# A change to a kernel

A Trainium2 kernel in raw Bass. Each change is traced through the code before it is run; then its result is given, and at the end why.

## The inputs

From the reference program:

~~~python
kernel_name = 'mk_perceiver_d1_seqx_r8_7da994'
~~~

The reference program's inputs, by name, type and shape:

~~~text
x: float32 [64, 32, 256]
ctx_512: float32 [64, 257, 64]
L0_xattn_Wq: float32 [2048, 256]
L0_xattn_w_kc_q: float32 [16, 128, 192]
L0_xattn_w_kc_kv: float32 [16, 128, 64]
L0_xattn_W_qr: float32 [16, 192, 64]
L0_xattn_W_kr: float32 [16, 64, 64]
L0_xattn_Wo: float32 [256, 2048]
L0_attn_q_w: float32 [2048, 256]
L0_attn_kr_w: float32 [256, 256]
L0_attn_down_w: float32 [256, 256]
L0_attn_upk_w: float32 [256, 256]
L0_attn_upv_w: float32 [512, 256]
L0_attn_o_w: float32 [256, 2048]
L0_ffn_w_gate: float32 [1024, 256]
L0_ffn_w_up: float32 [1024, 256]
L0_ffn_w_down: float32 [256, 1024]
~~~

## The kernel

This version passes the check below. Parts that the changes do not touch are left out, as marked.

~~~python
from contextlib import ExitStack
import concourse.bass as bass
from concourse import mybir
F32 = mybir.dt.float32
I32 = mybir.dt.int32
F32R = mybir.dt.float32r
ALU = mybir.AluOpType
ACT = mybir.ActivationFunctionType
AX = mybir.AxisListType
P = 128
D = 256
KD = D // P
NTOK = 64 * 32
NT = NTOK // P
BT = P // 32
EPS = 1e-5
NEWTON = 3
LN_STEPS = 4 + 2 * NEWTON
XP = 8
CH = 3
L = 257
LC = L // P
SG = 8
SC_PAIRS = 16
SU = 4
BD_ACT = 2
HC = 8
FT = 256
NF = NTOK // FT
def at_least(eng, sem, value):
    if not isinstance(value, int) or value > 0:
        eng.wait_ge(sem, value)
def is_tile(t, n):
    return isinstance(t, int) and t == n
def wait_alone(eng, sem, value, tick):
    eng.wait_ge(sem, value)
    eng.sem_inc(tick, 1)
def perceiver(nc, a, out):
    ctx = ExitStack()
    with ctx:
        ARENA, RARENA, XARENA = 37840, 15360, 8192
        arena = ctx.enter_context(nc.sbuf_tensor("arena", [P, ARENA], F32))
        with nc.sbuf_tensor("xarena", [P, XARENA], F32) as xarena:
            pass
        rarena = ctx.enter_context(nc.sbuf_tensor("rarena", [P, RARENA], F32R))
        ps = ctx.enter_context(nc.psum_tensor("ps", [P, 8, 512], F32))
        def shaped(v, shape):
            if len(shape) == 2:
                v = v.rearrange("p (a b) -> p a b", a=shape[0])
            if len(shape) == 3:
                v = v.rearrange("p (a b c) -> p a b c", a=shape[0], b=shape[1])
            if len(shape) == 4:
                v = v.rearrange("p (a b c d) -> p a b c d", a=shape[0], b=shape[1], c=shape[2])
            return v
        top, rtop, xtop = [0], [0], [0]
        def words(shape):
            n = 1
            for w in shape:
                n *= w
            return n
        def carve(*shape):
            start = top[0]
            top[0] += words(shape)
            assert top[0] <= ARENA, top[0]
            return shaped(arena[:, start:top[0]], shape)
        def xcarve(*shape):
            start = xtop[0]
            xtop[0] += words(shape)
            assert xtop[0] <= XARENA, xtop[0]
            return shaped(xarena[:, start:xtop[0]], shape)
        def rcarve(*shape):
            start = rtop[0]
            rtop[0] += words(shape)
            assert rtop[0] <= RARENA, rtop[0]
            return shaped(rarena[:, start:rtop[0]], shape)
        ident = carve(P)
# ... lines 77 to 85 left out
        SCOS = carve(CH * P)
        SSIN = carve(CH * P)
        MASK = carve(32)
        EVEN = carve(2)
        WK = carve(KD, SU, P)
        WV = carve(KD, 512)
        a0 = top[0]
        A = carve(KD, XP, CH * P)
        o0 = top[0]
        SM = carve(XP, CH, P)
        W2 = carve(XP, D)
        XCOS = carve(CH, 32)
        XSIN = carve(CH, 32)
        KCOS = carve(2, L)
        NCOS = carve(LC + 2, 2 * 64)
        raw0 = top[0]
        top[0] = a0
        WQS = carve(KD, SG, 2 * P)
        rF0 = carve(2, HC * P)
        rD = rF0.rearrange("p a b -> p (a b)").rearrange("p (h d) -> p h d", h=HC)
        top[0] = o0
        WOS = carve(SC_PAIRS, D)
        top[0] = raw0
        RING = 3
        PAIR = 2 * D + CH * P + CH * P + P + 2 * 64 + 2 * D
        ring = carve(RING, PAIR)
        rdown = carve(KD, D)
        rupk = carve(KD, D)
        rupv = carve(KD, 512)
        rkrw = carve(KD, SG, 2 * 16)
        m1 = carve(2, CH * P)
        m2 = carve(2, CH * P)
        rsp = carve(2, P)
        top[0] = raw0
        kraw = carve(2, 2, L)
        assert top[0] <= raw0 + PAIR
        at = carve(2, 2, L)
        nmax = carve(2, 2)
        rsum = carve(2, 2)
        rinv = carve(2, 2)
        aT = carve(2, 2, LC * P)
        aTlast = carve(2, P)
        rwide = carve(4, P)
        assert top[0] <= raw0 + 2 * PAIR
        top[0] = raw0 + 2 * PAIR
        nraw = carve(2, LC + 2, 2 * 64)
        kvn = carve(BT, LC + 2, 64)
        KT = xcarve(BT, L)
        xq = xcarve(2, 2, BT, P)
        top[0] = raw0
# ... lines 136 to 153 left out
        WD = rcarve(2, HC, D)
        WGU = rcarve(2, KD, 2, HC * P)
        hF = rcarve(2, KD, 2 * FT)
        hT = rcarve(2, 2, FT)
        def QB(i):
            return ps[:, i, 0:CH * P]
        def SC(t, p):
            return ps[:, 0:2, 0:L] if is_tile(t, NT - 1) and p % 2 else ps[:, 2:4, 0:L]
        TR = ps[:, 4:6, 0:(LC + 1) * P]
        QT = ps[:, 6, :]
        CX = ps[:, 7, 0:P]
        RB = ps[:, 7, P:2 * P]
        def LNT(bank):
            return ps[:, bank, 256:512].rearrange("p (k t) -> p k t", k=KD)
        SCS = ps[:, 2:4, 0:2 * P]
        TRS = ps[:, 4, 0:2 * P]
        AVS = ps[:, 5, :]
        VPS = ps[:, 6, :]
        OPS = ps[:, 7, 0:D]
        GU = ps[:, 0:2, :]
        def DN(odd):
            return ps[:, 2:4, 0:D] if odd else ps[:, 4:6, 0:D]
        def sem(name):
            return ctx.enter_context(nc.semaphore(name))
        ld_x = [sem("ld_x0"), sem("ld_x1")]
        ld_tab = sem("ld_tab")
# ... lines 180 to 183 left out
        ld_kv = [sem(f"ld_kv{i}") for i in range(2)]
# ... lines 185 to 189 left out
        lnT_evac = sem("lnT_evac")
        lnF_lo = sem("lnF_lo")
        wf_hi = sem("wf_hi")
        wf_lo = sem("wf_lo")
        h_hi = sem("h_hi")
        h_sum = sem("h_sum")
        fold_done = sem("fold_done")
        fold_evac = sem("fold_evac")
        kz_roped = sem("kz_roped")
        kv_mul = sem("kv_mul")
        kv_roped = sem("kv_roped")
        qb_done = sem("qb_done")
        rope_mul = sem("rope_mul")
        rope_added = sem("rope_added")
        qt_done = sem("qt_done")
        q_ready = sem("q_ready")
        sc_done = sem("sc_done")
        mx_ready = sem("mx_ready")
        exp_done = sem("exp_done")
# ... lines 209 to 213 left out
        av_done = sem("av_done")
# ... lines 215 to 248 left out
        op_done = sem("op_done")
        op_evac = sem("op_evac")
# ... lines 251 to 254 left out
        NFOLD = 4 * XP + 2 * KD
        FB = 4
        def fold_out(k, width):
            return ps[:, 2 + k % FB, 0:width]
        def raw(p):
            at, out = 0, []
            for n in (2 * D, CH * P, CH * P, P, 2 * 64, 2 * D):
                out.append(ring[:, p % RING, at:at + n])
                at += n
            return out
        def q_part(q, p, par):
            pp = (p + 7) % 8
            return q[:, 1 - par if p else par, pp // 4, :, 32 * (pp % 4):32 * (pp % 4) + 32]
        def x_tiles(eng, step):
            for p in range(XP):
                step(0, p, True, True, False, 0)
            with eng.Fori(0, NT // 2 - 1) as h:
                for par in (1, 0):
                    for p in range(XP):
                        step(2 * h + 2 - par, p, True, True, True, par)
            for p in range(XP):
                step(NT - 1, p, False, True, True, 1)
# ... lines 277 to 306 left out
        def _(sp):
            xt = a["x"].rearrange("b s d -> (b s) d").rearrange("(t p) d -> p t d", p=P)
            sp.dma_start(ring[:, 0], a["pairs"][0]).then_inc(ld_w[0], 16)
            sp.dma_start(ident, a["ident"]).then_inc(ld_x[0], 16)
            sp.dma_start(xres[:, 0:NT // 2], xt[:, 0:NT // 2]).then_inc(ld_x[0], 16)
            sp.dma_start(ring[:, 1], a["pairs"][1]).then_inc(ld_w[1], 16)
            sp.dma_start(xres[:, NT // 2:], xt[:, NT // 2:]).then_inc(ld_x[1], 16)
            sp.dma_start(XCOS, a["xcos"]).then_inc(ld_tab, 16)
            sp.dma_start(XSIN, a["xsin"]).then_inc(ld_tab, 16)
            sp.dma_start(KCOS, a["kcos"]).then_inc(ld_tab, 16)
            sp.dma_start(NCOS, a["ncos"]).then_inc(ld_tab, 16)
            for p in range(2, RING):
                sp.dma_start(ring[:, p], a["pairs"][p]).then_inc(ld_w[p], 16)
            for p in range(RING, XP):
                sp.wait_ge(fold_done, 4 * (p - RING + 1))
                sp.dma_start(ring[:, p % RING], a["pairs"][p]).then_inc(ld_w[p], 16)
                if p == RING:
                    sp.dma_start(rdown, a["down"]).then_inc(ld_v, 16)
                    sp.dma_start(rupv, a["upv"]).then_inc(ld_v, 16)
                    sp.dma_start(rupk, a["upk"]).then_inc(ld_k, 16)
                    sp.dma_start(rkrw, a["krw"]).then_inc(ld_k, 16)
            sp.dma_start(SCOS, a["scos"]).then_inc(ld_s2, 16)
            sp.dma_start(SSIN, a["ssin"]).then_inc(ld_s2, 16)
            sp.dma_start(MASK, a["mask"]).then_inc(ld_s2, 16)
            sp.dma_start(EVEN, a["even"]).then_inc(ld_s2, 16)
            sp.wait_ge(fold_done, 4 * (XP - 1))
            def load_kv(b, i, roped):
                at_least(sp, kv_roped, roped)
                at_least(sp, kz_roped, roped)
                sp.dma_start(kraw[:, i], a["kvT"][bass.ds(b, 1)].rearrange("o p a l -> (o p) a l")).then_inc(ld_kv[i], 16)
                sp.dma_start(nraw[:, i], a["kvn"][bass.ds(b, 1)].rearrange("o p c d -> (o p) c d")).then_inc(ld_kv[i], 16)
            load_kv(0, 0, 0)
            load_kv(1, 1, 0)
            with sp.Fori(1, 32) as j:
                load_kv(2 * j, 0, 2 * j - 1)
                load_kv(2 * j + 1, 1, 2 * j)
            sp.wait_ge(qb_done, XP * NT)
            sp.dma_start(WQS, a["qS"]).then_inc(ld_s, 16)
            sp.dma_start(rF[0], a["gu"][:, 0]).then_inc(ld_f, 16)
            sp.wait_ge(op_done, NT)
            sp.dma_start(WOS, a["oS"]).then_inc(ld_o, 16)
            sp.dma_start(rF[1], a["gu"][:, 1]).then_inc(ld_f, 16)
            sp.wait_ge(wf_lo, 2)
            sp.dma_start(rD, a["wd"]).then_inc(ld_d, 16)
            ot = out.rearrange("b s d -> (b s) d").rearrange("(t p) d -> p t d", p=P)
            def store(t, done):
                sp.wait_ge(fresid_done, done)
                sp.dma_start(ot[:, bass.ds(2 * t, 2)], xres[:, bass.ds(2 * t, 2)]).then_inc(ld_out, 16)
            with sp.Fori(0, NF) as t:
                store(t, 2 * t + 2)
            sp.wait_ge(ld_out, 16 * NF)
        @block.gpsimd
        def _(pool):
            def rope_transposed(i, loaded):
                pool.wait_ge(ld_kv[i], loaded)
                nc.gpsimd.tensor_tensor(kraw[:, i], kraw[:, i], KCOS, ALU.mult).then_inc(kv_mul, 1)
            def rope_rows(slot, i, batch):
                nc.gpsimd.tensor_tensor(nraw[:, i], nraw[:, i], NCOS, ALU.mult).then_inc(rows_mul, 1)
                pool.wait_ge(rows_mul, batch + 1)
                nc.gpsimd.tensor_tensor(kvn[:, slot], nraw[:, i, :, 0:64], nraw[:, i, :, 64:128],
                                        ALU.add).then_inc(kv_roped, 1)
            def step(t, p, has_q, has_a, has_prev, par):
                n = 8 * t + p
                i = p % 2
                def add_products():
                    if has_q:
                        pool.wait_ge(rope_mul, n + 9)
                        nc.gpsimd.tensor_tensor(m1[:, i], m1[:, i], m2[:, i], ALU.add).then_inc(rope_added, 1)
                if p:
                    add_products()
                if has_a:
                    wait_alone(pool, ri_ready, n + 1, pool_tick)
                    nc.gpsimd.tensor_copy(rwide[:, p % 4].rearrange("p (e d) -> p e d", e=2),
                                          rinv[:, i].unsqueeze(2).to_broadcast([P, 2, 64])).then_inc(rwide_ready, 1)
                if not p:
                    add_products()
                if has_a and p % 2 and (p < 4 or has_q):
                    rope_transposed((p // 2) % 2, 64 * t + (64 if p < 4 else 96))
                if (p == 0 and has_a and has_prev) or (p in (2, 4) and has_a) or (p == 6 and has_a and has_q):
                    slot = (p // 2 + 1) % 4
                    if has_prev or p == 6:
                        pool.wait_ge(av_done, n - 4)
                    rope_rows(slot, slot % 2, 4 * t + p // 2 + 1)
            for p in range(XP - 1):
                step(-1, p, True, False, False, 1)
            pool.wait_ge(fold_done, 4 * (XP - 1))
            pool.wait_ge(ld_tab, 64)
            for b in range(2):
                rope_transposed(b, 32)
                if b == 0:
                    step(-1, XP - 1, True, False, False, 1)
                rope_rows(b, b, b)
            x_tiles(pool, step)
            pool.wait_ge(av_done, XP * NT)
            nc.gpsimd.memset(kz, 0.0)
            nc.gpsimd.memset(bd, 0.0).then_inc(bd_zero, 1)
            def s_step(t, q, cur, prev):
                u = SU * t + q
                i = q % 2
                def add(g):
                    pool.wait_ge(srope_mul, 2 * u + g + 1)
                    a1 = r1[:, g, 0:2 * P].rearrange("p (c b s) -> p c b s", c=2, b=BT)
                    a2 = r2[:, g, 0:2 * P].rearrange("p (c b s) -> p c b s", c=2, b=BT)
                    if g == 0:
                        nc.gpsimd.tensor_tensor(rk[:, i], r1[:, 0, 2 * P:], r2[:, 0, 2 * P:], ALU.add)
                    nc.gpsimd.tensor_tensor(rq[:, i, g].rearrange("p (b c s) -> p c b s", b=BT, c=2), a1, a2,
                                            ALU.add).then_inc(srope_added, 1)
                softmax = (q and cur) or (not q and prev)
                w = sm[:, 1 - i].rearrange("p (g t) -> p g t", g=8)
                if cur:
                    add(0)
                if softmax:
                    pool.wait_ge(smax_ready, u)
                    nc.gpsimd.tensor_tensor(w, w, smax[:, 1 - i].unsqueeze(2).to_broadcast([P, 8, 32]),
                                            ALU.subtract).then_inc(sshifted, 1)
                if cur:
                    add(1)
                if softmax:
                    pool.wait_ge(srcp_ready, u)
                    nc.gpsimd.tensor_tensor(w, w, srcp[:, 1 - i].unsqueeze(2).to_broadcast([P, 8, 32]),
                                            ALU.mult).then_inc(sweights_ready, 1)
            s_tiles(pool, step, s_step)
            def f_step(t, j, cur, prev, after, odd):
                n = HC * t + j
                if cur:
                    if not isinstance(n, int) or n > 1:
                        wait_alone(pool, down_done, n - 1, pool_tick)
                    wait_alone(pool, h_sum, n + 1, pool_tick)
                    nc.gpsimd.tensor_copy(hT[:, j % 2, 0], hid[:, j % 2]).then_inc(h_hi, 1)
            f_tiles(pool, s_step, f_step)
        @block.scalar
        def _(act):
            def lnT_out(count, t, bank=6):
                wait_alone(act, lnT_done, count, act_tick)
                nc.scalar.copy(hnT[:, :, bass.ds(t * P, P)], LNT(bank)).then_inc(lnT_evac, 1)
            def lnF_out(count, t, half, bank=6):
                wait_alone(act, lnT_done, count, act_tick)
                nc.scalar.copy(hF[:, 0, :, bass.ds(t % 2 * FT + half * P, P)], LNT(bank)).then_inc(lnT_evac, 1)
            def step(t, p, has_q, has_a, has_prev, par):
                n = 8 * t + p
                i = p % 2
                def take_queries():
                    if (p and has_q) or (not p and has_a):
                        act.wait_ge(qt_done, n + 8)
                        nc.scalar.copy(q_part(xq, p, par), QT[:, 0:P].rearrange("p (b s) -> p b s", b=BT)).then_inc(q_ready, 1)
                if has_a:
                    act.wait_ge(mx_ready, n + 1)
                    at_least(act, tr_done, n - 1)
                    for e in range(2):
                        nc.scalar.activation(at[:, i, e], SC(t, p)[:, e], ACT.Exp, bias=nmax[:, i, e:e + 1],
                                             accum_out=rsum[:, i, e:e + 1]).then_inc(exp_done, 1)
                if not p:
                    take_queries()
                if (p and has_a) or (not p and has_prev):
                    act.wait_ge(tr_done, n)
                    at_least(act, av_done, n - 2)
                    nc.scalar.copy(aT[:, 1 - i], TR[:, :, 0:LC * P])
                    nc.scalar.copy(aTlast[0:2, 1 - i], TR[0:2, 0, LC * P:]).then_inc(tr_evac, 1)
                if p == 6 and has_a and has_prev:
                    lnT_out(t + NT, t - 1, 5)
                if p:
                    take_queries()
                if (p >= 2 and has_a) or (p < 2 and has_prev):
                    act.wait_ge(av_done, n - 1)
                    at_least(act, cx_evac, n - 3)
                    nc.scalar.copy(rsp[:, i], RB).then_inc(rb_evac, 1)
            k = 0
            for p in range(XP):
                for kc in range(KD):
                    act.wait_ge(fold_done, k + 1)
                    nc.scalar.copy(A[:, kc, p, :], fold_out(k, CH * P)).then_inc(fold_evac, 1)
                    k += 1
                    if p and kc == 1:
                        lnT_out(2 * p - 1, 2 * p - 2, 7)
                act.wait_ge(fold_done, k + 1)
                nc.scalar.copy(SM[:, p].rearrange("p c m -> p (c m)"), fold_out(k, CH * P)).then_inc(fold_evac, 1)
                k += 1
                act.wait_ge(fold_done, k + 1)
                nc.scalar.copy(W2[:, p], fold_out(k, D)).then_inc(fold_evac, 1)
                k += 1
                if p:
# ... lines 488 to 490 left out
            for kc in range(KD):
# ... lines 492 to 495 left out
                for g in range(2):
                    nc.scalar.copy(w[:, :, :, g, 0:16], rotated[:, :, g])
                    last = nc.scalar.copy(w[:, :, :, g, 16:32], folded[:, :, g])
                last.then_inc(fold_evac, 1)
                k += 1
                lnT_out(NT - 1 + kc, NT - 2 + kc, 7)
            step(-1, XP - 1, True, False, False, 1)
            for kc in range(KD):
                act.wait_ge(fold_done, k + 1)
                nc.scalar.copy(WV[:, kc], fold_out(k, 512)).then_inc(fold_evac, 1)
                k += 1
            x_tiles(act, step)
            act.wait_ge(ld_s2, 64)
            def s_step(t, q, cur, prev):
                u = SU * t + q
                i = q % 2
                if q == 1 and cur:
                    if prev:
                        wait_alone(act, v_done, t, act_tick)
                    nc.scalar.copy(hs, hnT[:, :, bass.ds(t * P, P)]).then_inc(tile_copied, 1)
                if (q >= 3 and cur) or (q < 3 and prev):
                    act.wait_ge(sav_done, u - 2)
                    at_least(act, sproj_done, u - 3)
                    for g in range(2):
                        src = AVS[:, g * 256:(g + 1) * 256].rearrange("p (b c s) -> p b c s", b=BT, c=2)
                        dst = ctxS[:, 1 - i, 2 * g:2 * g + 2].rearrange("p c (b s) -> p b c s", b=BT)
                        last = nc.scalar.copy(dst, src)
                    last.then_inc(sctx_evac, 1)
                if cur:
                    act.wait_ge(srope_added, 2 * u + 1)
                    at_least(act, sscore_done, u - 1)
                    for g in range(2):
                        nc.scalar.mul(kz[:, i, g, g * P:(g + 1) * P], rk[:, i], EVEN[:, g:g + 1])
                        for half in range(2):
                            mine = slice(64 * half + 32 * g, 64 * half + 32 * g + 32)
                            other = slice(64 * half + 32 * (1 - g), 64 * half + 32 * (1 - g) + 32)
                            last = nc.scalar.copy(kz[other, i, g, (1 - g) * P:(2 - g) * P], rk[mine, i])
                    last.then_inc(keys_masked, 1)
                if (q and cur) or (not q and prev):
                    act.wait_ge(sshifted, u)
                    nc.scalar.activation(sm[:, 1 - i], sm[:, 1 - i], ACT.Exp).then_inc(sexp_done, 1)
                if (q >= 2 and cur) or (q < 2 and prev):
                    if cur and not prev and q == 2:
                        act.wait_ge(bd_zero, 1)
                    act.wait_ge(strans_done, u - 1)
                    at_least(act, sav_done, u - 3)
                    for b in range(BD_ACT):
                        last = nc.scalar.copy(bd[32 * b:32 * b + 32, i, :, 64 * b:64 * b + 64],
                                              TRS[32 * b:32 * b + 32].rearrange("p (g c) -> p g c", g=4))
                    last.then_inc(bd_act, 1)
                if q == 2 and cur:
                    act.wait_ge(v_done, t + 1)
                    at_least(act, sav_done, SU * t)
                    nc.scalar.copy(v, VPS).then_inc(v_evac, 1)
                if cur and not prev and q == 3:
                    lnT_out(2 * NT, NT - 1, 7)
                if is_tile(t, NT - 1):
                    if q == 0:
                        act.wait_ge(ld_f, 32)
                    nc.scalar.copy(WGU[:, 0, q // 2, q % 2], rF[q // 2][:, q % 2]).then_inc(wf_hi, 1)
                if not cur and q == 0:
                    for k in range(2):
                        lnF_out(2 * NT + 1 + k, 0, k, k)
                if not cur and q == 1:
                    act.wait_ge(ld_d, 16)
                    nc.scalar.copy(WD[:, 0], rD).then_inc(wf_hi, 1)
            s_tiles(act, step, s_step)
            def f_step(t, j, cur, prev, after, odd):
                n = HC * t + j
                if cur:
                    act.wait_ge(gu_done, n + 1)
                    at_least(act, h_sum, n - 1)
                    nc.scalar.activation(sil[:, j % 2], GU[:, j % 2, 0:FT], ACT.Silu).then_inc(silu_done, 1)
                if after and j in (4, 6):
                    lnF_out(2 * NT + 2 * t + 3 + j // 6, t + 1, j // 6)
            f_tiles(act, s_step, f_step)
        @block.tensor
        def _(pe):
            def product(o, w, x, first=True, last=True):
                n = len(w)
                for j, ((wh, wl), (xh, xl)) in enumerate(zip(w, x)):
                    nc.tensor.matmul(o, wh, xh, start=first and j == 0, stop=False)
                    nc.tensor.matmul(o, wh, xl, start=False, stop=False)
                    ins = nc.tensor.matmul(o, wl, xh, start=False, stop=last and j == n - 1)
                return ins
            def fold_bank(i):
                at_least(pe, fold_evac, i - FB + 1)
            def ln_transposes(count, half, bank=6):
                pe.wait_ge(hn_ready, count)
                for kc in range(KD):
                    last = nc.tensor.transpose(LNT(bank)[:, kc], hn[:, half, kc * P:(kc + 1) * P], ident)
                last.then_inc(lnT_done, 1)
            def step(t, p, has_q, has_a, has_prev, par):
                n = 8 * t + p
                i = p % 2
                if has_a:
                    pe.wait_ge(q_ready, 8 * t + 4 * (p % 2) + 4)
                    if p % 2 == 0:
                        pe.wait_ge(kz_roped, 4 * t + p // 2 + 1)
                    if is_tile(t, NT - 1) and p:
                        pe.wait_ge(exp_done, 2 * n - 2)
                        pe.wait_ge(rope_mul, XP * NT)
                    else:
                        at_least(pe, exp_done, 2 * n)
                    for e in range(2):
                        rows = slice(64 * e, 64 * e + 64)
                        last = nc.tensor.matmul(SC(t, p)[:, e], xq[rows, par, p % 2, p // 2], KT[rows, p // 2],
                                                start=True, stop=True)
                    last.then_inc(sc_done, 1)
                def context_queries():
                    if (p and has_q) or (not p and has_a):
                        pe.wait_ge(rope_added, n + 8)
                        at_least(pe, q_ready, n + 7)
                        if p == 2 and has_prev:
                            pe.wait_ge(op_evac, t)
                        for c, e in ((0, 0), (1, 1), (2, 0), (2, 1)):
                            last = nc.tensor.matmul(QT[64 * e:64 * e + 64, 0:P], SM[:, (p + 7) % 8, c, 64 * e:64 * e + 64],
                                                    m1[:, 1 - i, c * P:(c + 1) * P], start=c < 2, stop=c == 2)
                        last.then_inc(qt_done, 1)
                if has_q:
                    at_least(pe, rope_mul, n + 7)
                    if is_tile(t, -1):
                        pe.wait_ge(fold_evac, 4 * p + 4)
# ... lines 619 to 630 left out
                if p == 2 and has_prev:
                    pe.wait_ge(cx_evac, 8 * t)
                    pe.wait_ge(q_ready, n + 7 if has_q else XP * NT)
                    for pr in range(XP):
                        last = nc.tensor.matmul(QT[:, 0:D], ctxT[:, pr], W2[:, pr], start=pr == 0, stop=pr == XP - 1)
                    last.then_inc(op_done, 1)
                if (p and has_a) or (not p and has_prev):
# ... lines 638 to 643 left out
                    for e in range(2):
                        for c in range(LC):
                            nc.tensor.transpose(TR[:, e, c * P:(c + 1) * P], at[:, 1 - i, e, c * P:(c + 1) * P], ident)
                    last = nc.tensor.transpose(TR[0:2, 0, LC * P:], at[:, 1 - i, :, L - 1], ident)
                    last.then_inc(tr_done, 1)
                values = (p >= 2 and has_a) or (p < 2 and has_prev)
                slot = (p + 6) % 8 // 2
                if values:
                    pe.wait_ge(rwide_ready, n - 1)
                    at_least(pe, cx_evac, n - 2)
                    nc.tensor.transpose(RB, rwide[:, (p + 6) % 4], ident)
                if p:
                    context_queries()
                if values:
                    pe.wait_ge(tr_evac, n - 1)
                    if p % 2 == 0:
                        pe.wait_ge(kv_roped, 4 * t + p // 2)
                    for e in range(2):
                        nc.tensor.matmul(CX[64 * e:64 * e + 64, :], kvn[:, slot, LC + e], aTlast[:, i],
                                         start=True, stop=False)
                    for c in range(LC):
                        for e in range(2):
                            last = nc.tensor.matmul(CX[64 * e:64 * e + 64, :], kvn[:, slot, c],
                                                    aT[:, i, e, c * P:(c + 1) * P],
                                                    start=False, stop=c == LC - 1)
                    last.then_inc(av_done, 1)
            def first_rows(t):
                at_least(pe, lnT_evac, t)
                ln_transposes(t + 1, t % 2, 7)
# ... lines 673 to 705 left out
            for up, width in ((rupk, D), (rupv, 512)):
# ... lines 707 to 710 left out
                                                start=m == 0, stop=m == KD - 1)
                    last.then_inc(fold_done, 1)
                    k += 1
                    if up is rupk:
                        first_rows(NT - 2 + kc)
                if up is rupk:
                    step(-1, XP - 1, True, False, False, 1)
            pe.wait_ge(fold_evac, NFOLD)
            pe.wait_ge(lnT_evac, NT)
            x_tiles(pe, step)
            pe.wait_ge(lnT_evac, 2 * NT - 1)
            pe.wait_ge(ld_s, 16)
            pe.wait_ge(exp_done, 2 * XP * NT)
            pe.sem_inc(sproj_done, 1)
            def s_step(t, q, cur, prev):
                u = SU * t + q
                i = q % 2
                def project(g):
                    tok = bass.ds(t * P, P)
                    at_least(pe, srope_mul, 2 * u + g - 1)
                    for c in range(CH - g):
                        cols = slice(c * P, (c + 1) * P)
                        for kc in range(KD):
                            w = WQS[:, kc, 2 * q + g, cols] if c < 2 else WK[:, kc, q]
                            last = nc.tensor.matmul(QB(g)[:, cols], w, hnT[:, kc, tok], start=kc == 0, stop=kc == KD - 1)
                    last.then_inc(sqk_done, 1)
# ... lines 737 to 831 left out
        def _(dve):
            def ln_part(part, count, t, half=0):
# ... lines 834 to 840 left out
                elif part == 2:
                    nc.vector.tensor_scalar(var[:, 0], mv[:, 0, 1:2], EPS, None, ALU.add).then_inc(ln_step, 1)
                elif part == 3:
                    nc.vector.tensor_scalar(rstd[:, 0].bitcast(I32), var[:, 0].bitcast(I32), -0.5, float(0x5F3759DF),
                                            ALU.mult, ALU.add)
                    nc.vector.tensor_scalar(nhalf[:, 0], var[:, 0], -0.5, None, ALU.mult).then_inc(ln_step, 1)
                elif part < LN_STEPS and part % 2 == 0:
                    nc.vector.scalar_tensor_tensor(corr[:, 0], rstd[:, 0], rstd[:, 0], nhalf[:, 0], ALU.mult,
                                                   ALU.mult).then_inc(ln_step, 1)
                elif part < LN_STEPS:
                    nc.vector.scalar_tensor_tensor(rstd[:, 0], corr[:, 0], 1.5, rstd[:, 0], ALU.add,
                                                   ALU.mult).then_inc(ln_step, 1)
                else:
                    wait_alone(dve, lnT_done, count + NT - half, dve_tick)
                    nc.vector.tensor_scalar(hn[:, half], row, mv[:, 0, 0:1], rstd[:, 0], ALU.subtract,
                                            ALU.mult).then_inc(hn_ready, 1)
            def lnF_rest(count, t, half, bank=6):
                dve.wait_ge(lnT_evac, count)
                tok = bass.ds(t % 2 * FT + half * P, P)
                nc.vector.tensor_tensor(hF[:, 1, :, tok], LNT(bank), hF[:, 0, :, tok], ALU.subtract).then_inc(lnF_lo, 1)
            def first_statistics(half):
                h = slice(half * NT // 2, (half + 1) * NT // 2)
                steps = [(3 * NEWTON + 4) * half]
                def chained(ins):
                    steps[0] += 1
                    ins.then_inc(pre_step, 1)
                    dve.wait_ge(pre_step, steps[0])
                dve.wait_ge(ld_x[half], 32 - 16 * half)
                for t in range(NT)[h]:
                    last = nc.vector.bn_stats(stats[:, t], xres[:, t])
                chained(last)
                for t in range(NT)[h]:
                    last = nc.vector.bn_aggr(mv[:, t], stats[:, t])
                chained(last)
                chained(nc.vector.tensor_scalar(var[:, h], mv[:, h, 1:2], EPS, None, ALU.add))
                nc.vector.tensor_scalar(rstd[:, h].bitcast(I32), var[:, h].bitcast(I32), -0.5, float(0x5F3759DF),
                                        ALU.mult, ALU.add)
                chained(nc.vector.tensor_scalar(nhalf[:, h], var[:, h], -0.5, None, ALU.mult))
                for m in range(NEWTON):
                    chained(nc.vector.tensor_tensor(corr[:, h], rstd[:, h], rstd[:, h], ALU.mult))
                    chained(nc.vector.tensor_tensor(corr[:, h], corr[:, h], nhalf[:, h], ALU.mult))
                    chained(nc.vector.scalar_tensor_tensor(rstd[:, h], corr[:, h], 1.5, rstd[:, h], ALU.add, ALU.mult))
            first_statistics(0)
            dve.wait_ge(ld_tab, 64)
            def keys_sum(batch, slot):
                dve.wait_ge(kv_mul, batch + 1)
                nc.vector.tensor_tensor(KT[:, slot], kraw[:, slot % 2, 0], kraw[:, slot % 2, 1],
                                        ALU.add).then_inc(kz_roped, 1)
            def step(t, p, has_q, has_a, has_prev, par):
                n = 8 * t + p
                i = p % 2
                def reciprocals():
                    dve.wait_ge(exp_done, 2 * n + 2)
                    at_least(dve, rwide_ready, n - 1)
                    nc.vector.reciprocal(rinv[:, i], rsum[:, i]).then_inc(ri_ready, 1)
                def norm(slot):
                    part = 4 * (p - 3) + slot
                    if has_prev and has_a and 3 <= p <= 5 and part <= LN_STEPS:
                        if part == 0:
                            wait_alone(dve, op_evac, t, dve_tick)
                        ln_part(part, t - 1, t - 1)
                if (p >= 3 and has_a) or (p < 3 and has_prev):
                    dve.wait_ge(av_done, n - 2)
                    if p == 3:
                        at_least(dve, op_done, t)
                    pm = (p + 5) % 8
                    dst = ctxT[:, 4 * (pm % 2):4 * (pm % 2) + 4, 32 * (pm // 2):32 * (pm // 2) + 32]
                    dve.wait_ge(rb_evac, n - 2)
                    nc.vector.tensor_tensor(dst, CX.rearrange("p (g s) -> p g s", g=4),
                                            rsp[:, 1 - i].rearrange("p (g s) -> p g s", g=4), ALU.mult).then_inc(cx_evac, 1)
                if has_a:
                    dve.wait_ge(sc_done, n + 1)
                    nc.vector.reduce_max(nmax[:, i], SC(t, p), AX.X, negate=True).then_inc(mx_ready, 1)
                norm(0)
                if has_q:
                    dve.wait_ge(qb_done, n + 9)
                    at_least(dve, rope_added, n + 7)
                    at_least(dve, qt_done, n + 7)
                    q = QB(i).rearrange("p (c b s) -> p c b s", c=CH, b=BT)
                    r1v = m1[:, i].rearrange("p (c b s) -> p c b s", c=CH, b=BT)
                    r2v = m2[:, i].rearrange("p (c b s) -> p c b s", c=CH, b=BT)
                    cos = XCOS.unsqueeze(2).to_broadcast([P, CH, BT, 32])
                    sin = XSIN.unsqueeze(2).to_broadcast([P, CH, BT, 32])
                    nc.vector.tensor_tensor(r1v, q, cos, ALU.mult)
                    nc.vector.tensor_tensor(r2v[0:64], q[64:128], sin[0:64], ALU.mult)
                if p == 0 and has_a:
                    reciprocals()
                if has_q:
                    nc.vector.tensor_tensor(r2v[64:128], q[0:64], sin[64:128], ALU.mult).then_inc(rope_mul, 1)
                norm(1)
                batch, slot = 4 * t + p // 2 + 1, (p // 2 + 1) % 4
                next_keys = has_a and p % 2 == 0 and (p < 6 or has_q) and (p or has_prev)
                if has_a and p:
                    reciprocals()
                if next_keys:
                    keys_sum(batch, slot)
                if p == 2 and has_prev:
                    dve.wait_ge(op_done, t)
                    xt = xres[:, bass.ds(t - 1, 1)].rearrange("p o d -> p (o d)")
                    nc.vector.tensor_tensor(xt, xt, QT[:, 0:D], ALU.add).then_inc(op_evac, 1)
                norm(2)
                norm(3)
            for p in range(XP):
                for t in (2 * p, 2 * p + 1):
                    at_least(dve, lnT_done, t - 1)
                    nc.vector.tensor_scalar(hn[:, t % 2], xres[:, t], mv[:, t, 0:1], rstd[:, t], ALU.subtract,
                                            ALU.mult).then_inc(hn_ready, 1)
                if p:
                    step(-1, p - 1, True, False, False, 1)
                else:
                    first_statistics(1)
            step(-1, XP - 1, True, False, False, 1)
            dve.wait_ge(fold_done, 4 * XP)
            nc.vector.memset(aTlast, 0.0)
            for b in range(2):
                keys_sum(b, b)
            x_tiles(dve, step)
            dve.wait_ge(ld_s2, 64)
            dve.sem_inc(sresid_done, 1)
            def s_step(t, q, cur, prev):
                u = SU * t + q
                i = q % 2
                def rope(g):
                    dve.wait_ge(sqk_done, 2 * u + g + 1)
                    at_least(dve, sscore_done, u - 1)
                    at_least(dve, srope_added, 2 * u + g - 1)
                    n = (CH - g) * P
                    nc.vector.tensor_tensor(r1[:, g, 0:n], QB(g)[:, 0:n], SCOS[:, 0:n], ALU.mult)
                    nc.vector.tensor_tensor(r2[0:64, g, 0:n], QB(g)[64:128, 0:n], SSIN[0:64, 0:n], ALU.mult)
                    nc.vector.tensor_tensor(r2[64:128, g, 0:n], QB(g)[0:64, 0:n], SSIN[64:128, 0:n],
                                            ALU.mult).then_inc(srope_mul, 1)
                def norm(slot):
                    if cur and not prev and q in (1, 2) and 6 * (q - 1) + slot <= LN_STEPS:
                        if 6 * (q - 1) + slot == 0:
                            dve.wait_ge(op_evac, NT)
                        ln_part(6 * (q - 1) + slot, NT - 1, NT - 1)
                    if is_tile(t, NT - 1) and 6 * (q % 2) + slot <= LN_STEPS:
                        ln_part(6 * (q % 2) + slot, NT + q // 2, q // 2, q // 2)
# ... lines 979 to 985 left out
                if softmax:
                    dve.wait_ge(sscore_done, u)
                    at_least(dve, strans_done, u - 2)
                    nc.vector.scalar_tensor_tensor(w, SCS[:, 1 - i].rearrange("p (g t) -> p g t", g=8), 0.125,
                                                   MASK.unsqueeze(1).to_broadcast([P, 8, 32]), ALU.mult,
                                                   ALU.add).then_inc(smasked, 1)
                norm(1)
                if softmax:
# ... lines 994 to 1016 left out
                if q == 3 and prev:
                    dve.wait_ge(sproj_done, SU * t + 1)
                    xt = xres[:, bass.ds(t - 1, 1)].rearrange("p o d -> p (o d)")
                    nc.vector.tensor_tensor(xt, xt, OPS, ALU.add).then_inc(sresid_done, 1)
                if is_tile(t, NT - 1):
                    dve.wait_ge(wf_hi, q + 1)
# ... lines 1023 to 1033 left out
            def f_step(t, j, cur, prev, after, odd):
                n = HC * t + j
                def norm(slot):
                    part = 4 * (j % 3) + slot
                    if after and j < 6 and part <= LN_STEPS:
                        ln_part(part, NT + 2 * t + 2 + j // 3, 2 * t + 2 + j // 3)
                if j == 2 and prev:
                    dve.wait_ge(down_done, HC * t)
                    xt = xres[:, bass.ds(2 * t - 2, 2)]
                    nc.vector.tensor_tensor(xt, xt, DN(not odd), ALU.add).then_inc(fresid_done, 2)
                if after and j in (5, 7):
                    lnF_rest(2 * NT + 2 * t + 3 + j // 7, t + 1, j // 7)
                if cur:
                    dve.wait_ge(silu_done, n + 1)
                    at_least(dve, hidden_ready, n - 1)
                    nc.vector.tensor_tensor(hid[:, j % 2], GU[:, j % 2, FT:2 * FT], sil[:, j % 2],
                                            ALU.mult).then_inc(h_sum, 1)
                norm(0)
                if (j and cur) or (not j and prev):
# ... lines 1053 to 1059 left out
def _layout(x, ctx, Wq, kcq, kckv, Wqr, Wkr, Wo, q_w, kr_w, down, upk, upv, o_w, wg, wu, wd):
    import numpy as np
    f = np.float32
    C = np.ascontiguousarray
    r = np.arange(P)
    def angles(n, dims, width):
        return (np.arange(n, dtype=f)[:, None] * (f(1) / f(10000) ** (np.arange(0, width, 2, dtype=f) / f(width)))[None, :])[:, dims]
# ... lines 1067 to 1083 left out
    for e in range(2):
        kr[e, :, :, e] = Wkr.reshape(XP, 2, 64, 64)[:, e].transpose(2, 0, 1)
    o["pairs"] = np.concatenate([Wq.reshape(XP, 2, P, D).transpose(0, 2, 1, 3).reshape(XP, P, 2 * D), kcq,
                                 qr.reshape(P, XP, CH * P).transpose(1, 0, 2), kr.reshape(P, XP, P).transpose(1, 0, 2),
                                 kckv.reshape(XP, 2, P, 64).transpose(0, 2, 1, 3).reshape(XP, P, 128),
                                 Wo.reshape(D, XP, 2, P).transpose(1, 3, 2, 0).reshape(XP, P, 2 * D)], 2)
    sw = (np.arange(64) + 32) % 64
    sign = np.where(np.arange(64) < 32, f(-1), f(1))
    both = np.stack([ctx, ctx[:, :, sw]], 1)
    o["kvT"] = C(np.tile(both.transpose(0, 3, 1, 2), (1, 2, 1, 1)))
    ang = angles(L, np.arange(64) // 2, 64)
    cs = np.stack([np.cos(ang), np.sin(ang) * sign])
    o["kcos"] = C(np.tile(cs.transpose(2, 0, 1), (2, 1, 1))).astype(f)
    def chunks(v):
        o = np.zeros(v.shape[:-3] + (P, LC + 2, 2, 64), f)
        for c in range(LC):
            o[..., :, c, :, :] = np.moveaxis(v[..., c * P:(c + 1) * P, :], -3, -2)
        for e in range(2):
            o[..., e, LC + e, :, :] = v[..., L - 1, :]
        return o.reshape(v.shape[:-3] + (P, LC + 2, 128))
    o["kvn"] = chunks(both)
    o["ncos"] = chunks(cs)
    o["qS"] = C(q_w.reshape(SC_PAIRS, 2, 2, 32, KD, P).transpose(5, 4, 0, 2, 1, 3).reshape(P, KD, SG, 2 * P))
    o["oS"] = C(o_w.reshape(D, SC_PAIRS, P).transpose(2, 1, 0))
# ... lines 1108 to 1112 left out
    ang = angles(32, j, 64).T[:, np.tile(np.arange(32), BT)]
    sgn = np.where(r < 64, f(-1), f(1))[:, None]
    roped = (j < 16)[:, None]
# ... lines 1116 to 1123 left out
def kernel(x, ctx_512, L0_xattn_Wq, L0_xattn_w_kc_q, L0_xattn_w_kc_kv, L0_xattn_W_qr, L0_xattn_W_kr, L0_xattn_Wo,
# ... lines 1125 to 1135 left out
    aps = {k: nc.dram_tensor(f"in_{k}", v.shape, F32, kind="ExternalInput").ap() for k, v in arrays.items()}
    o = nc.dram_tensor("out_0", (64, 32, D), F32, kind="ExternalOutput").ap()
# ... lines 1138 to 1141 left out
~~~

## The check

Each version is built for the chip and then run in the instruction-level simulator with its race detector on. The run must end, and the outputs must be finite and agree with the reference within bounds. A version can fail by a data race, a semaphore race, a deadlock, NaN or inf, wrong values, a read of memory that it has not written, or a refusal by the build. The simulator fills memory that was never written with NaN and refuses most reads of bytes that still belong to an earlier tile.

## Change 1, to the kernel above

~~~diff
--- before.py
+++ after.py
@@ -96,7 +96,6 @@
         W2 = carve(XP, D)
         XCOS = carve(CH, 32)
         XSIN = carve(CH, 32)
-        KCOS = carve(2, L)
         NCOS = carve(LC + 2, 2 * 64)
         raw0 = top[0]
         top[0] = a0
@@ -117,8 +116,6 @@
         m2 = carve(2, CH * P)
         rsp = carve(2, P)
         top[0] = raw0
-        kraw = carve(2, 2, L)
-        assert top[0] <= raw0 + PAIR
         at = carve(2, 2, L)
         nmax = carve(2, 2)
         rsum = carve(2, 2)
@@ -161,6 +158,7 @@
             return ps[:, 0:2, 0:L] if is_tile(t, NT - 1) and p % 2 else ps[:, 2:4, 0:L]
         TR = ps[:, 4:6, 0:(LC + 1) * P]
         QT = ps[:, 6, :]
+        KX = ps[:, 6, P:P + L]
         CX = ps[:, 7, 0:P]
         RB = ps[:, 7, P:2 * P]
         def LNT(bank):
@@ -196,7 +194,7 @@
         fold_done = sem("fold_done")
         fold_evac = sem("fold_evac")
         kz_roped = sem("kz_roped")
-        kv_mul = sem("kv_mul")
+        k_rows = sem("k_rows")
         kv_roped = sem("kv_roped")
         qb_done = sem("qb_done")
         rope_mul = sem("rope_mul")
@@ -313,7 +311,6 @@
             sp.dma_start(xres[:, NT // 2:], xt[:, NT // 2:]).then_inc(ld_x[1], 16)
             sp.dma_start(XCOS, a["xcos"]).then_inc(ld_tab, 16)
             sp.dma_start(XSIN, a["xsin"]).then_inc(ld_tab, 16)
-            sp.dma_start(KCOS, a["kcos"]).then_inc(ld_tab, 16)
             sp.dma_start(NCOS, a["ncos"]).then_inc(ld_tab, 16)
             for p in range(2, RING):
                 sp.dma_start(ring[:, p], a["pairs"][p]).then_inc(ld_w[p], 16)
@@ -332,8 +329,6 @@
             sp.wait_ge(fold_done, 4 * (XP - 1))
             def load_kv(b, i, roped):
                 at_least(sp, kv_roped, roped)
-                at_least(sp, kz_roped, roped)
-                sp.dma_start(kraw[:, i], a["kvT"][bass.ds(b, 1)].rearrange("o p a l -> (o p) a l")).then_inc(ld_kv[i], 16)
                 sp.dma_start(nraw[:, i], a["kvn"][bass.ds(b, 1)].rearrange("o p c d -> (o p) c d")).then_inc(ld_kv[i], 16)
             load_kv(0, 0, 0)
             load_kv(1, 1, 0)
@@ -357,10 +352,8 @@
             sp.wait_ge(ld_out, 16 * NF)
         @block.gpsimd
         def _(pool):
-            def rope_transposed(i, loaded):
+            def rope_rows(slot, i, batch, loaded):
                 pool.wait_ge(ld_kv[i], loaded)
-                nc.gpsimd.tensor_tensor(kraw[:, i], kraw[:, i], KCOS, ALU.mult).then_inc(kv_mul, 1)
-            def rope_rows(slot, i, batch):
                 nc.gpsimd.tensor_tensor(nraw[:, i], nraw[:, i], NCOS, ALU.mult).then_inc(rows_mul, 1)
                 pool.wait_ge(rows_mul, batch + 1)
                 nc.gpsimd.tensor_tensor(kvn[:, slot], nraw[:, i, :, 0:64], nraw[:, i, :, 64:128],
@@ -380,22 +373,17 @@
                                           rinv[:, i].unsqueeze(2).to_broadcast([P, 2, 64])).then_inc(rwide_ready, 1)
                 if not p:
                     add_products()
-                if has_a and p % 2 and (p < 4 or has_q):
-                    rope_transposed((p // 2) % 2, 64 * t + (64 if p < 4 else 96))
-                if (p == 0 and has_a and has_prev) or (p in (2, 4) and has_a) or (p == 6 and has_a and has_q):
-                    slot = (p // 2 + 1) % 4
-                    if has_prev or p == 6:
-                        pool.wait_ge(av_done, n - 4)
-                    rope_rows(slot, slot % 2, 4 * t + p // 2 + 1)
+                if has_a and p % 2 == 0 and (p < 4 or has_q):
+                    if has_prev or p >= 4:
+                        pool.wait_ge(av_done, n - 2)
+                    rope_rows((p // 2 + 2) % 4, (p // 2) % 2, 4 * t + p // 2 + 2, 32 * t + (32 if p < 4 else 48))
             for p in range(XP - 1):
                 step(-1, p, True, False, False, 1)
             pool.wait_ge(fold_done, 4 * (XP - 1))
-            pool.wait_ge(ld_tab, 64)
+            pool.wait_ge(ld_tab, 48)
             for b in range(2):
-                rope_transposed(b, 32)
-                if b == 0:
-                    step(-1, XP - 1, True, False, False, 1)
-                rope_rows(b, b, b)
+                rope_rows(b, b, b, 16)
+            step(-1, XP - 1, True, False, False, 1)
             x_tiles(pool, step)
             pool.wait_ge(av_done, XP * NT)
             nc.gpsimd.memset(kz, 0.0)
@@ -442,6 +430,9 @@
             def lnF_out(count, t, half, bank=6):
                 wait_alone(act, lnT_done, count, act_tick)
                 nc.scalar.copy(hF[:, 0, :, bass.ds(t % 2 * FT + half * P, P)], LNT(bank)).then_inc(lnT_evac, 1)
+            def keys_out(batch, slot):
+                act.wait_ge(k_rows, batch + 1)
+                nc.scalar.copy(KT[:, slot], KX).then_inc(kz_roped, 1)
             def step(t, p, has_q, has_a, has_prev, par):
                 n = 8 * t + p
                 i = p % 2
@@ -464,6 +455,8 @@
                     nc.scalar.copy(aTlast[0:2, 1 - i], TR[0:2, 0, LC * P:]).then_inc(tr_evac, 1)
                 if p == 6 and has_a and has_prev:
                     lnT_out(t + NT, t - 1, 5)
+                if has_a and p % 2 == 0 and (p < 6 or has_q):
+                    keys_out(4 * t + p // 2 + 1, (p // 2 + 1) % 4)
                 if p:
                     take_queries()
                 if (p >= 2 and has_a) or (p < 2 and has_prev):
@@ -504,6 +497,7 @@
                 act.wait_ge(fold_done, k + 1)
                 nc.scalar.copy(WV[:, kc], fold_out(k, 512)).then_inc(fold_evac, 1)
                 k += 1
+            keys_out(0, 0)
             x_tiles(act, step)
             act.wait_ge(ld_s2, 64)
             def s_step(t, q, cur, prev):
@@ -585,6 +579,16 @@
                 for kc in range(KD):
                     last = nc.tensor.transpose(LNT(bank)[:, kc], hn[:, half, kc * P:(kc + 1) * P], ident)
                 last.then_inc(lnT_done, 1)
+            def transposed_keys(batch, slot):
+                pe.wait_ge(kv_roped, batch + 1)
+                for c in range(LC):
+                    for e in range(2):
+                        nc.tensor.matmul(KX[64 * e:64 * e + 64, c * P:(c + 1) * P], kvn[:, slot, c], ident,
+                                         start=True, stop=True)
+                for e in range(2):
+                    last = nc.tensor.matmul(KX[64 * e:64 * e + 64, L - 1:L], kvn[:, slot, LC + e], ident[:, e:e + 1],
+                                            start=True, stop=True)
+                last.then_inc(k_rows, 1)
             def step(t, p, has_q, has_a, has_prev, par):
                 n = 8 * t + p
                 i = p % 2
@@ -606,6 +610,8 @@
                     if (p and has_q) or (not p and has_a):
                         pe.wait_ge(rope_added, n + 8)
                         at_least(pe, q_ready, n + 7)
+                        if p % 2 and has_a:
+                            pe.wait_ge(kz_roped, 4 * t + p // 2 + 2 if p < 7 or has_q else 4 * NT)
                         if p == 2 and has_prev:
                             pe.wait_ge(op_evac, t)
                         for c, e in ((0, 0), (1, 1), (2, 0), (2, 1)):
@@ -654,6 +660,10 @@
                     nc.tensor.transpose(RB, rwide[:, (p + 6) % 4], ident)
                 if p:
                     context_queries()
+                if has_a and p % 2 == 0 and (p < 6 or has_q):
+                    if p == 0:
+                        pe.wait_ge(q_ready, n + 8)
+                    transposed_keys(4 * t + p // 2 + 1, (p // 2 + 1) % 4)
                 if values:
                     pe.wait_ge(tr_evac, n - 1)
                     if p % 2 == 0:
@@ -717,6 +727,7 @@
                     step(-1, XP - 1, True, False, False, 1)
             pe.wait_ge(fold_evac, NFOLD)
             pe.wait_ge(lnT_evac, NT)
+            transposed_keys(0, 0)
             x_tiles(pe, step)
             pe.wait_ge(lnT_evac, 2 * NT - 1)
             pe.wait_ge(ld_s, 16)
@@ -881,11 +892,7 @@
                     chained(nc.vector.tensor_tensor(corr[:, h], corr[:, h], nhalf[:, h], ALU.mult))
                     chained(nc.vector.scalar_tensor_tensor(rstd[:, h], corr[:, h], 1.5, rstd[:, h], ALU.add, ALU.mult))
             first_statistics(0)
-            dve.wait_ge(ld_tab, 64)
-            def keys_sum(batch, slot):
-                dve.wait_ge(kv_mul, batch + 1)
-                nc.vector.tensor_tensor(KT[:, slot], kraw[:, slot % 2, 0], kraw[:, slot % 2, 1],
-                                        ALU.add).then_inc(kz_roped, 1)
+            dve.wait_ge(ld_tab, 48)
             def step(t, p, has_q, has_a, has_prev, par):
                 n = 8 * t + p
                 i = p % 2
@@ -928,12 +935,8 @@
                 if has_q:
                     nc.vector.tensor_tensor(r2v[64:128], q[0:64], sin[64:128], ALU.mult).then_inc(rope_mul, 1)
                 norm(1)
-                batch, slot = 4 * t + p // 2 + 1, (p // 2 + 1) % 4
-                next_keys = has_a and p % 2 == 0 and (p < 6 or has_q) and (p or has_prev)
                 if has_a and p:
                     reciprocals()
-                if next_keys:
-                    keys_sum(batch, slot)
                 if p == 2 and has_prev:
                     dve.wait_ge(op_done, t)
                     xt = xres[:, bass.ds(t - 1, 1)].rearrange("p o d -> p (o d)")
@@ -952,8 +955,6 @@
             step(-1, XP - 1, True, False, False, 1)
             dve.wait_ge(fold_done, 4 * XP)
             nc.vector.memset(aTlast, 0.0)
-            for b in range(2):
-                keys_sum(b, b)
             x_tiles(dve, step)
             dve.wait_ge(ld_s2, 64)
             dve.sem_inc(sresid_done, 1)
@@ -1090,10 +1091,8 @@
     sw = (np.arange(64) + 32) % 64
     sign = np.where(np.arange(64) < 32, f(-1), f(1))
     both = np.stack([ctx, ctx[:, :, sw]], 1)
-    o["kvT"] = C(np.tile(both.transpose(0, 3, 1, 2), (1, 2, 1, 1)))
     ang = angles(L, np.arange(64) // 2, 64)
     cs = np.stack([np.cos(ang), np.sin(ang) * sign])
-    o["kcos"] = C(np.tile(cs.transpose(2, 0, 1), (2, 1, 1))).astype(f)
     def chunks(v):
         o = np.zeros(v.shape[:-3] + (P, LC + 2, 2, 64), f)
         for c in range(LC):
~~~

### Trace

1. Hunks in order.
 - The `KCOS` and `kraw` carves go; arena offsets shift.
 - New `KX = ps[:, 6, P:P + L]`: bank 6, columns 128 to 384.
 - `kv_mul` becomes `k_rows`.
 - SP: the `KCOS` and `kvT` DMAs go, with the `kz_roped` wait in `load_kv`.
 - Pool: `rope_transposed` goes; `rope_rows` gets a load wait and runs two steps earlier; `ld_tab` 64 becomes 48; `step(-1, 7)` moves after both setup ropings.
 - ACT: `keys_out` copies `KX` to `KT`, before `x_tiles` and at even p.
 - PE: `transposed_keys` writes `KX`; `context_queries` waits on `kz_roped` at odd p; p = 0 gets a `q_ready` wait.
 - DVE: `keys_sum` goes; `ld_tab` 48.
 - `_layout`: `kvT` and `kcos` go.

2. Space. From raw0: `at` 0..1028, three small tiles to 1040, `aT` to 2064, `aTlast` to 2320, `rwide` to 2832, against the assertion at 2·PAIR = 4096. `nraw` keeps 4096..5120 and `kvn` ends at 6144 = 3·PAIR. `at` now lies in ring slot 0 (pair 6), and `aTlast` in slot 1 (pair 7). `nc.vector.memset(aTlast, 0.0)` follows `fold_done, 4 * XP`, and `at` is first written in step(0,0), later still. `nraw` and `kvn` lie in slot 2, whose pair 5 is finished at `fold_done` 28. The setup use closes. The second-phase carves at raw0 are left out, so what now aliases `at` late in the phase cannot be read.

3. Table and key loads. `ld_tab` gets XCOS, XSIN and NCOS: 48, matching the two printed waits. For `ld_kv`, batch b needs 16·(b//2 + 1). Setup b = 0, 1: 16. At t = 0, p = 0, batch 2: 32. At t = 7, p = 4, batch 32: 32·7 + 48 = 272 = 16·17. At t = 15, p = 2, batch 63: 512 = 16·32. All agree. Each `load_kv` waits for `kv_roped` of the batch two before it, so one DMA per semaphore is in flight, and the `nraw` half is already consumed.

4. Pool slots. Batch 4t + p//2 + 2 goes to slot (p//2 + 2) % 4. Its old batch served pairs n−4 and n−3; the last value product of those makes `av_done` n−2, which is the wait. At t = 0, p = 0 and 2, slots 2 and 3 are fresh; p = 4 waits for 2. The `av_done` n−2 comes from PE step n−1, which does not need this roping. Totals: 2 + 15·4 + 2 = 64 batches. Closed.

5. Values and legality. `kvn[:, slot, c]` is [128, 64] and `ident` [128, 128], so the product is the 64 × 128 transpose. Chunk LC+e holds the last key at row e only, and `ident[:, e:e + 1]` selects it. Both 64-row halves and all 257 columns are written, inside one bank (385 columns at most). Keys and rows use the same `cs` table, so values agree with the old `KT`. ACT may read PSUM and write SBUF. Every new matmul has `start=True`, and no accumulation group in bank 6 is left open across it, so cleared bits harm nothing.

6. Does ACT reading `QT[:, 0:P]` meet PE writing `KX`? At p = 2, 4, 6 ACT does `keys_out` before `take_queries`, so the query copy follows `k_rows`. At p = 0 ACT takes queries first, and `pe.wait_ge(q_ready, n + 8)` covers it. For the setup `transposed_keys(0, 0)`, `fold_evac, NFOLD` is reached after ACT's step(-1, 7); the Trainium skill states that ScalarE is strict FIFO. Closed.

7. Does a later PE write meet ACT reading `KX`? At p = 1, t = 3, the wait is `kz_roped` 14, which is batch 13 as produced at p = 0. At even p the score block waits 4t + p//2 + 1, which also covers the preceding batch; step(0,0) waits 1 for the setup batch. On the last tile odd steps make no context queries, but the even score wait precedes the next bank 6 write: at t = 15, p = 2 it waits 62, covering batch 61. Closed.

8. Could the new waits form a cycle? At p = 0 PE waits for ACT's `q_ready`, which needs the exponentials of step n; their scores were issued at the start of that PE step, and the DVE maximum needs `rb_evac` n−2 from ACT step n−1. At p = 2 the `op_evac` wait needs DVE reciprocals, hence ACT exponentials, which precede `keys_out`. No cycle appears in the printed lines.

9. Does DVE reading the output projection meet PE writing `KX`? The projection writes `QT[:, 0:D]`, columns 0 to 255 of bank 6, at p = 2. DVE reads it with `nc.vector.tensor_tensor(xt, xt, QT[:, 0:D], ALU.add).then_inc(op_evac, 1)`. `KX` overlaps it in columns 128 to 255.
 For t = 1, has_q is true: `context_queries` at p = 2 executes `pe.wait_ge(op_evac, t)` before `transposed_keys`. This trip and the middle ones close.
 For t = 15, `x_tiles` calls `step(NT - 1, p, False, True, True, 1)`. At p = 2 the condition `(p and has_q) or (not p and has_a)` is false, so the whole body, including `pe.wait_ge(op_evac, t)`, is skipped. The new block has condition `has_a and p % 2 == 0 and (p < 6 or has_q)`, which is true, and calls `transposed_keys(62, 2)`.

10. Does another wait imply `op_evac` 15 there, with n = 122? PE after the projection waits for `rwide_ready` 121 and `cx_evac` 120, then `kv_roped` 63. The `cx_evac` 120 increment comes in DVE step 122 before its maximum; the projection read comes after `reciprocals()`, at the end of that step. `kv_roped` 63 comes from Pool at p = 0 and needs `av_done` 118. `rwide_ready` 121 belongs to the previous step. None follows the DVE read. The q_ready wait for p = 0 is absent at p = 2. Some transpose-wait lines are left out; nothing printed shows an `op_evac` wait among them.

11. Timing at that place. PE issues the projection, five transposes, the `RB` transpose and then the `KX` matmuls. DVE must first wait for `exp_done` 2n + 2 = 246, then take reciprocals, then read bank 6. PE waits for none of that, so the overwrite can precede or overlap the read. The Trainium skill says that two engines on one bank and quadrant at once raise a collision, and that PE does not stall for it. Even without overlap, columns 128 to 255 of the residual for tile 14 could take keys.

12. Remaining place: p = 4 at t = 15 again writes `KX`; the score wait for 63 orders it only after ACT's copy of batch 62. The DVE read is likely past by then, and the fault of step 9 comes first.

13. Weighing: counts, operands and the other bank 6 handovers close. The last tile loses the only printed wait between DVE's read of `QT[:, 0:D]` and PE's new write of `KX`. This is an unordered PSUM access, which the race detector should report at t = 15, p = 2, before wrong outputs are compared. The forecast is a data race.

Verdict before the run: it fails with a data race (chance of passing: 7 in 100).

### Result

The version failed with a data race.

~~~text
PsumBankConflict: PSUM bank conflict (core 0): DVE READ(ps) and the earlier PE WRITE(ps) both use PSUM bank 6, partitions 0-31, and nothing orders them: the earlier instruction is PE instruction #3646 and engine DVE is only synchronized with PE instructions through #3635.
Prior Instruction I-3576 :  PE Matmult out=[dt.float32@ps_set+3456:[[4096, 64], [1, 1]]] in=[dt.float32@arena_set:[[37840, 128], [1, 1]], dt.float32@arena_set+29602:[[37840, 128], [1, 64]]] start_tensor_calc=True stop_tensor_calc=True tile_size=(128, 64) tile_position=(0, 0) 
Current Instruction I-5872 : DVE TensorTensor wait:S[op_done]>=15 out=[dt.float32@arena_set+3712:[[37840, 128], [1, 256]]] in=[dt.float32@arena_set+3712:[[37840, 128], [1, 256]], dt.float32@ps_set+3072:[[4096, 128], [1, 256]]] op=AluOpType.add  update:S[op_evac]++1
~~~

## Trying a fix

Step 9: DVE I-5872 (`op_done` 15) reads `ps_set+3072`, columns 0 to 255; PE I-3576 wrote `ps_set+3456`, column 384 of bank 6, the last of `KX`. Their columns differ, but bank 6 is shared. `transposed_keys(62, 2)` needs `op_evac` 15 itself, since the last tile skips `context_queries`.

~~~diff
--- before.py
+++ after.py
@@ -664,4 +664,6 @@
                     if p == 0:
                         pe.wait_ge(q_ready, n + 8)
+                    if p == 2 and has_prev and not has_q:
+                        pe.wait_ge(op_evac, t)
                     transposed_keys(4 * t + p // 2 + 1, (p // 2 + 1) % 4)
                 if values:
~~~

The wait puts every `KX` write of batches 62 and 63 after DVE's read, whose increment is the fifteenth. DVE needs the projection, the scores and the exponentials of that step, all issued earlier by PE or free of `KX`, so no cycle appears. Batch 63 is also held behind `kz_roped` 63. The main risk is the second phase, which the run had not finished: its left-out carves may now alias `at` or its neighbours differently. Chance of passing: 79 in 100.

The patched version passed the check.

The pass confirms that `op_evac` 15 closes the fault and that the waits form no deadlock; no later fault showed. The patch cures it (the patched version was not run on a chip). It gives up the overlap between DVE's read and PE's batch 62 keys in one step. The cause's "the last tile skips `context_queries`" is too wide: at p = 0 its body runs, through `(not p and has_a)`; it is skipped at p = 2.

## Why change 1 failed

Before the change, the printed code writes nothing to bank 6 after the projection at t = 15, p = 2 while DVE reads it, so the skipped wait harmed nothing. The rule is in the message and on the Trainium skill's page about PSUM: engines that share a bank and quadrant at once collide, with no stall. A chip can therefore be harmed, by error 1004 or a wrong residual (not run).

The trace in hindsight. The trace's forecast was right, by the true cause. Step 9 decided it. Step 10 has one false phrase: "`rwide_ready` 121 belongs to the previous step"; Pool raises it to n+1, so 121 comes from step 120, two before 122. The conclusion stands, since that also precedes the DVE read. Step 10 noted left-out transpose waits; the result settles that none orders the pair. Step 12's "likely past by then" can be made firm: at p = 4 PE waits for `cx_evac` 122, raised in DVE step 124 after the read, so p = 4 needs no wait of its own. The `raw0` aliases in step 2 rested on left-out lines; the patched version's pass shows no fault from them.

To carry over. When new writes are put into a PSUM bank that another engine reads, check the peeled last iteration: a wait inside a block conditioned on has_q does not protect a new block whose condition still holds without it.
